# A change to a kernel

A Trainium2 kernel in Tile. Each change is traced through the code before it is run; then its result is given, and at the end why.

## The inputs

From the reference program:

~~~python
kernel_name = 'mk_gnn_resnorm_d1_gnn_r8_2b60a8'
~~~

The reference program's inputs, by name, type and shape:

~~~text
x: float32 [1250, 512]
src: int32 [40000]
dst: int32 [40000]
edge_attr_3: float32 [40000, 3]
edge_weight: float32 [40000]
L0_gnn_W1: float32 [128, 128]
L0_gnn_b1: float32 [128]
L0_gnn_W2: float32 [20, 384]
L0_gnn_b2: float32 [384]
L0_gnn_W3: float32 [128, 384]
L0_gnn_b3: float32 [384]
L0_gnn_U: float32 [128, 128]
L0_gnn_V: float32 [128, 128]
L0_gnn_Wu1: float32 [256, 128]
L0_gnn_bu1: float32 [128]
L0_gnn_Wu2: float32 [128, 384]
L0_gnn_bu2: float32 [384]
~~~

## The kernel

This version passes the check below. Parts that the changes do not touch are left out, as marked.

~~~python
import itertools
import math
from contextlib import ExitStack
import numpy as np
import concourse.bass as bass
import concourse.tile as tile
from concourse import mybir
from concourse._compat import with_exitstack
F32 = mybir.dt.float32
F16 = mybir.dt.float16
BF16 = mybir.dt.bfloat16
F32R = mybir.dt.float32r
# ... lines 13 to 16 left out
PSUM = bass.MemoryType.PSUM
P = 128
C = 128
V = 3 * C
R_CUT = 1.4415
N_RBF = 20
# ... lines 23 to 26 left out
FEAT = 32
BIAS_ROWS = 65
CARRY = 4
CHUNK = 512
TPC = CHUNK // P
CPG = 4
SHARE = 16
MARGIN = 8
WIN = SHARE + 2 * MARGIN
GSPAN = CPG * SHARE
REACH = GSPAN - SHARE + WIN
KEPT = P - 2 * MARGIN
# ... lines 39 to 44 stand in the diff
LAG = 2
def by_component(ap):
# ... lines 47 to 71 left out
):
    nc = tc.nc
    n_nodes, width = x.shape
    n_edges = src.shape[0]
    NB = -(-n_nodes // P)
    tail = n_nodes - (NB - 1) * P
    NCH = -(-n_edges // CHUNK)
    NGR = -(-NCH // CPG)
    NCP = NGR * CPG
    sh = Shared()
# ... lines 82 to 87 stand in the diff
    fields = ctx.enter_context(tc.tile_pool(name="fields", bufs=1))
    sh.counts = fields.tile([P, NB, NGR * GSPAN + REACH - GSPAN], F16, name="counts")
    edges = sh.counts.rearrange("s a n -> s (a n)")[:NCP, : 10 * CHUNK].bitcast(F32)
    sh.att_r, sh.src_r, sh.wgt_r = (
        edges[:, a * CHUNK : (a + n) * CHUNK] for a, n in ((0, 3), (3, 1), (4, 1))
    )
    front_scope = ctx.enter_context(ExitStack())
    front = front_scope.enter_context(tc.tile_pool(name="front", bufs=1))
# ... lines 96 to 108 left out
    def numbers(shape, pattern, base, step, name):
        t = const.tile(shape, F32, name=name)
        nc.gpsimd.iota(
            t, pattern=pattern, base=base, channel_multiplier=step,
# ... lines 113 to 120 stand in the diff
    nc.vector.memset(ones, 1.0)
    warm = const.tile([P, 1], F32, name="warm")
    nc.vector.memset(warm, 0.0)
    def keep_warm(n):
        idle = ps_front.tile([P, 4 * P], F32, name="pp", bufs=4)
        for _ in range(n):
            nc.tensor.matmul(idle[:, :P], ones, ones, start=True, stop=True)
# ... lines 128 to 134 stand in the diff
    nc.vector.memset(sh.xt[:MARGIN, 0, :], 0.0)
    inside = SHARE * (NCP - 1) - MARGIN
    assert all(0 <= inside - (SHARE * c - MARGIN) < WIN for c in range(full, NCP))
    dst_r = front.tile([NCP, CHUNK], I32, name="dst_r")
    nc.gpsimd.memset(dst_r[unfilled:, :], inside)
    diff = front.tile([P, P], I32)
# ... lines 141 to 148 stand in the diff
    ]
    def load_inner(engine, cols, b0):
        load_nodes(engine, sh, sh.xt, b0, min(b0 + 4, NB - 1), cols)
    def load_outer(engine, cols):
        for b in (0, NB - 1):
# ... lines 154 to 160 stand in the diff
        load_inner(nc.gpsimd, slice(0, V), b0)
    load_outer(nc.gpsimd, slice(0, V))
    sh.b1_sb = load(nc.sync, b1.rearrange("(p o) -> p o", o=1), [C, 1], "b1_sb")
# ... lines 164 to 170 stand in the diff
    ident = const.tile([P, P], F32)
    nc.vector.tensor_scalar(ident, diff, 0.0, None, op0=ALU.is_equal)
    sh.ones_r = const.tile([BIAS_ROWS, P], BF16, name="ones_r")
# ... lines 174 to 178 left out
    w2_sb = const.tile([P, V + CARRY], F32)
# ... lines 180 to 183 left out
    place = front.tile([P, 3], F32)
# ... lines 185 to 206 left out
    sh.w2_sb = w2_sb
    sh.b3, sh.bu2 = b3, bu2
    nc.gpsimd.tensor_scalar(half_n, half_n, 0.5, None, op0=ALU.mult)
    sh.sel = const.tile([P, 2, P], F32, name="sel")
    for k in range(2):
        nc.gpsimd.tensor_scalar(sh.sel[:, k, :], lane, place[:, k : k + 1], None, op0=ALU.is_equal)
    sh.number = const.tile([P, 2 * P], F16, name="number")
    nc.gpsimd.iota(
        sh.number, pattern=[[1, 2 * P]], base=0, channel_multiplier=0,
        allow_small_or_imprecise_dtypes=True,
    )
    sh.basis = const.tile([P, TPC * CPG, FEAT], F32, name="basis")
    nc.gpsimd.memset(sh.basis[:, :, N_RBF:], 0.0)
    nc.gpsimd.memset(sh.basis[:, :, N_RBF], 1.0)
    sh.node_x = const.tile([P, width], F32, name="node_x")
    nc.gpsimd.memset(sh.node_x, 0.0)
    nc.gpsimd.memset(sh.att_r[unfilled:, :], 0.0)
    sh.shifts = const.tile([P, 16], F32, name="shifts")
    for k, shift in enumerate((MAGIC, -MAGIC, NORM, -0.5 + 0.5 / LOW, -0.5 + 0.5 / P)):
        nc.gpsimd.memset(sh.shifts[:, k : k + 1], shift)
    sh.ones, sh.ident, sh.lane, sh.part, sh.half_n = ones, ident, lane, part, half_n
    sh.carried = fields.tile([P, NGR, TPC * CPG, CARRY], F32, name="carried")
    sh.attr, sh.local = sh.carried[:, :, :, :3], sh.carried[:, :, :, 3]
    sh.weight = fields.tile([P, NGR, TPC * CPG], F32, name="weight")
    sh.src_i = fields.tile([P, NGR, TPC * CPG], I32, name="src_i")
    sh.src_f = fields.tile([P, NGR, TPC * CPG], F32, name="src_f")
    sh.table1 = tc.dram_tile([NB * P, V + 2 * C], F32, name="table1")
    sh.table2 = tc.dram_tile([NB * P, width], F32, name="table2")
# ... lines 235 to 244 left out
    sh.turn_tiles = turn_tiles
    sh.h_t = const.tile([C, NB * P], F32, name="h_t")
# ... lines 247 to 256 left out
        step = blocks[1] - blocks[0]
        hp = ps_front.tile([C, 4 * P], F32, name="pp", bufs=4)[:, : len(blocks) * P]
        nc.tensor.matmul(hp, sh.w1_sb, s_t, start=True, stop=True)
# ... lines 260 to 263 left out
    sh.bias = const.tile([BIAS_ROWS, V + 2 * C], BF16, name="bias")
# ... lines 265 to 271 left out
    sh.part_bias = part_bias
    places_of_rows = {
        b: sh.rooms[room][:, k, :]
        for room, blocks in enumerate(((1, 2, 3, 4), (5, 6, 7, 8), (0, 9)))
# ... lines 276 to 290 left out
    nc.gpsimd.tensor_scalar(sh.src_r, sh.src_r.bitcast(I32), float(MARGIN), None, op0=ALU.add)
    ends = front.tile([NCP, 2], F32)
# ... lines 293 to 339 left out
    sh.u_sb = load(nc.sync, u, [C, C], "u_sb")
    sh.v_sb = load(nc.sync, v, [C, C], "v_sb")
    sh.wu1_sb = load(nc.sync, wu1.rearrange("(h p) f -> p h f", p=C), [C, 2, C], "wu1_sb")
    sh.bu1_sb = load(nc.sync, bu1.rearrange("(p o) -> p o", o=1), [C, 1], "bu1_sb")
    sh.wu2_sb = load(
        nc.sync, wu2.rearrange("p (h c) -> p h c", c=C)[:, first_last, :], [C, 2, C], "wu2_sb"
    )
# ... lines 347 to 358 left out
def load_nodes(engine, sh, to, first, end, cols, at=0):
# ... lines 360 to 399 left out
def second_table(tc, sh):
    nc = tc.nc
    NB, width, x1, ident = sh.NB, sh.width, sh.x1, sh.ident
    with tc.tile_pool(name="upd1", bufs=1) as one, tc.tile_pool(
        name="upd2", bufs=1
    ) as two, tc.tile_pool(name="ps_upd", bufs=1, space=PSUM) as ps_upd:
# ... lines 406 to 486 left out
def first_table(tc, sh):
    nc = tc.nc
    NB = sh.NB
    with tc.tile_pool(name="node1", bufs=1) as one, tc.tile_pool(
        name="node2", bufs=2
    ) as two, tc.tile_pool(name="ps_node", bufs=2, space=PSUM) as ps_node:
# ... lines 493 to 517 left out
def windowed(tc, sh):
    nc = tc.nc
    NB, NGR, NCH, width = sh.NB, sh.NGR, sh.NCH, sh.width
# ... lines 521 to 523 left out
    BANK = 512
    EPG = TPC * CPG
    CASTS = 2
# ... lines 527 to 530 left out
    def lanes(g, i, j):
        c = g * CPG + j
        if c >= NCH:
            return 0
        n = CHUNK if c < NCH - 1 else last_rows
# ... lines 536 to 541 stand in the diff
        out = []
        for j in tiles(g, i):
            if out and lanes(g, i, out[-1][-1]) == lanes(g, i, j):
                out[-1].append(j)
# ... lines 546 to 551 stand in the diff
        return max(i for i in range(TPC) if lanes(g, i, j))
# ... lines 553 to 556 left out
    with tc.tile_pool(
        name="msg", bufs=4
# ... lines 559 to 567 stand in the diff
        ratio = pool.tile([P, NE], F32, name="ratio", bufs=1)
# ... lines 569 to 612 left out
        def work():
            return ps_work.tile([P, BANK], F32, name="work")
# ... lines 615 to 641 stand in the diff
            if part == 0:
                share = ratio[:, g * EPG : (g + n) * EPG].rearrange("p (g t) -> p g t", t=EPG)
                nc.vector.tensor_mul(
                    turn[:, :n], share[:, :, :, None].to_broadcast(shape),
                    halves[-1][:, None, None, :].to_broadcast(shape),
                )
            elif part in (1, 2):
                for k in range(part - 1, min(part, n)):
                    cols = slice(k * N_RBF * EPG, (k + 1) * N_RBF * EPG)
# ... lines 651 to 659 left out
        halves, fading = [sh.half_n], {0: fade[:, :EPG]}
        def spare_columns(links):
            spare = links[:, PARTS * REACH :]
# ... lines 663 to 666 left out
        def bring_fades(g):
# ... lines 668 to 671 left out
        def make_basis(g):
# ... lines 673 to 681 left out
        def turn_basis(g):
            tp = work()
            for i in range(TPC):
                nc.tensor.transpose(
                    tp[:, i * P : (i + 1) * P],
                    basis[:, i * CPG : (i + 1) * CPG, :].rearrange("p t f -> p (t f)"), ident,
# ... lines 688 to 726 stand in the diff
            onehots[t] = pool.tile([P, CPG, P], F16, name="one", bufs=3)
            for j in tiles(g, i):
                e = g * EPG + i * CPG + j
# ... lines 730 to 732 left out
        def mark_sources(t):
            g, i = batches[t]
            for j in tiles(g, i):
                e = g * EPG + i * CPG + j
                one = onehots[t][:, j, :]
                nc.scalar.activation(
# ... lines 739 to 745 stand in the diff
            of = factor_banks.enter_context(tc.tile_pool(name=name, bufs=1, space=PSUM))
# ... lines 747 to 779 stand in the diff
            for js, n, m in runs(g, i):
                e = g * EPG + i * CPG + js.start
                shape = [m, n, PARTS * WIN // 2, 2]
                nc.vector.tensor_tensor(
                    pair[:m, js, :].rearrange("p t (l h) -> p t l h", h=2),
                    number[:m, : PARTS * WIN].rearrange("p (l h) -> p l h", h=2)[
                        :, None
                    ].to_broadcast(shape),
                    column[:m, e : e + n, None, :].to_broadcast(shape),
                    op=ALU.is_equal,
                )
            pairs[t] = pair
        def add_messages(t):
# ... lines 793 to 809 stand in the diff
        def count_links(t):
            g, i = batches[t]
            if i == 0:
                adjs[g] = all_links
            adj, one, pair, js = adjs[g], onehots.pop(t), pairs.pop(t), tiles(g, i)
            to = adj[:, : PARTS * REACH].rearrange("s (p n) -> s p n", n=REACH)
            if i == 0 and g:
                nc.tensor.matmul(
                    to[:, :, : REACH - GSPAN], ident, passed.pop(g),
                    start=True, stop=False, skip_group_check=True,
                )
            for j in js:
                m = lanes(g, i, j)
                at = j * SHARE
                nc.tensor.matmul(
                    to[:, :, at : at + WIN], one[:m, j, :],
                    pair[:m, j, :].rearrange("e (p n) -> e p n", n=WIN),
                    start=(i == 0 and j == js[0] and g == 0), stop=(i == last_tile(g, j)),
                    skip_group_check=True,
                )
        def close_group(g):
            agg, rows = aggs.pop(g), group_rows(g)
# ... lines 832 to 844 left out
        def clear_unused(g):
            rows = group_rows(g)
# ... lines 847 to 871 left out
        x1s = {}
        blks = {}
# ... lines 874 to 880 stand in the diff
            )
        node_x = sh.node_x
        def fetch_nodes(b):
            rows = sh.n_nodes + MARGIN - b * P
            nc.gpsimd.memset(node_x[rows // 32 * 32 :, :], 0.0)
            load_nodes(nc.sync, sh, node_x[:, None, :], b, b + 1, slice(0, width), b)
        QUARTER = P // 4
        def fetch_part(b, k):
            low, high, node = places(sh, b)
            first, end = max(low, k * QUARTER), min(high, (k + 1) * QUARTER)
# ... lines 891 to 899 left out
        def keep_part(b, k):
            rows = slice(k * QUARTER, (k + 1) * QUARTER)
# ... lines 902 to 914 left out
        def keep_rest(b):
            both = sh.h_t[:, :width]
# ... lines 917 to 922 left out
            tp = work() if b < NB - 1 else ps_sum.tile([P, width], F32, name="agg")
# ... lines 924 to 930 left out
        def times_u(b):
# ... lines 932 to 938 left out
            nc.scalar.copy(vu, vu_p[:, :V])
# ... lines 940 to 946 stand in the diff
                )
            square = pool.tile([P, V], F32, name="square", bufs=1)
            nc.scalar.activation(square, vv_p[:, :V], AF.Square)
            vv = vv_p[:, :V]
# ... lines 951 to 954 left out
        def over_parts(out, flat, first):
            parts = flat.rearrange("p (c k) -> p k c", k=3)
# ... lines 957 to 1041 left out
        def dot_row(b):
# ... lines 1043 to 1050 left out
            nc.vector.tensor_mul(prod, x1s[b][:, :V], vv)
            upd[b] = [h_t, prod]
        def end_row(b):
# ... lines 1054 to 1064 stand in the diff
                nc.vector.tensor_add(s, prod, h_t[:, :C])
                return
            sp = work()
            layer(sp[:, :C], h_t, 1, False)
            over_parts(sp[:, :C], prod, False)
# ... lines 1070 to 1080 stand in the diff
        out_banks = {}
        def accumulator(b):
            if b in in_factors:
                return out_banks[b][:, 0, :]
# ... lines 1085 to 1091 stand in the diff
        def rows_from(ap, first, n):
            return ap[first * P : (first + n) * P, :].rearrange("(n p) f -> p n f", p=P)
# ... lines 1094 to 1111 left out
        def behind_rows(made):
            if ended:
                tc.add_manual_dep(
                    made.ins, ended[0].ins.name, sync,
                    reason="so that DVE ends the last rows with no other engine at its ports",
# ... lines 1117 to 1123 stand in the diff
                view = counts[:, begin:end, b * P : (b + wide) * P]
                if wide > 1:
                    assert end == begin + 1
                    view = view.rearrange("s a (b n) -> s (a b) n", n=P)
                cast = copy(to[:, n : n + m, :], view)
                behind_rows(cast)
                for k in range(m):
                    casts[(begin, b + k) if wide > 1 else (begin + k, b)] = to[:, n + k, :]
                n += m
        def products(acc, b, first, end, start, stop):
# ... lines 1134 to 1154 stand in the diff
                rest[b] = to
        def store_begun(chain, to):
            n = row_order.index(chain)
            nc.sync.dma_start(spilled[n * P : (n + 1) * P, :], to)
        def join_rest(chain):
# ... lines 1160 to 1164 left out
        def add_out(b, first, end):
            new = b not in accs
# ... lines 1167 to 1195 left out
        def store_out(b, queue, cols=slice(0, width)):
# ... lines 1197 to 1202 left out
        last_step = {}
        for t, (g, _) in enumerate(batches):
            last_step[g] = t
        first, early, late, dve, mid, amid = {}, {}, {}, {}, {}, {}
        def at(when, step, rank, fn, *args):
            when.setdefault(step, []).append((rank, fn, args))
        for g in range(NGR):
            end = last_step[g] + 1
# ... lines 1211 to 1218 left out
        for t in range(NT):
            if t + 1 < NT:
                at(first, t, 9, distances, t + 1)
                at(early, t, 5, mark_sources, t + 1)
# ... lines 1223 to 1238 stand in the diff
            begin = last_step[2 * b + 1] + 1
            begins.append(begin)
            if b < NB - 1:
                assert begin == 8 * b + 8
# ... lines 1243 to 1290 left out
            when, step, rank = last
            if begin + step < NT:
                ends[b] = end = begin + step
                at(when, end, rank, end_row, b)
                parts = (first, end + 1, 2), (dve, end + 1, 6)
            else:
                ends[b] = end = begin + step
                at(when, end, rank, end_row, b)
                parts = ((dve, end - 1, 2),)
            if b == NB - 3:
                parts = parts[0], (dve, NT - 1, 5)
            if b == NB - 2:
# ... lines 1303 to 1351 stand in the diff
        at(dve, NT - 4, 2, load_rest)
        for step, first_row in (NT - 2, 0), (NT - 1, 5):
            at(dve, step, 8, load_begun, first_row)
        for when, step, rank, bs in ((dve, NT + 1, 10, (0, 1)), (first, ends[NB - 1], 8, (2, 3))):
            at(when, step, rank, add_begun, bs)
        old = NB - 1
        units = [
# ... lines 1359 to 1363 left out
        spare = (
# ... lines 1365 to 1368 left out
        for when, step, n in spare:
# ... lines 1370 to 1372 left out
        copy = nc.gpsimd.tensor_copy
# ... lines 1374 to 1377 left out
        for when, step, rank, bs in (
            (dve, NT - 2, 9, (1, 2, 0)), (dve, NT - 2, 9, (3, 5)), (first, ends[NB - 1], 0, (6, 4)),
            (first, ends[NB - 1], 9, (old,)), (first, ends[NB - 1], 11, (old - 1,)),
        ):
# ... lines 1382 to 1384 left out
        def run(when, step):
            for _, fn, args in sorted(when.get(step, []), key=lambda task: task[0]):
                fn(*args)
# ... lines 1388 to 1400 left out
        def turn_attr(k, tp):
            sh.turn_tiles(tp, att_r, k, 3, sh.attr[:, :, :, k])
# ... lines 1403 to 1410 left out
        make_turns(0, 1, 3)
        make_basis(0)
        for _ in by_low:
            pass
# ... lines 1415 to 1437 stand in the diff
        three = node_x.rearrange("(r q) f -> r q f", q=32)[:3, 0, :]
        for h in range(2):
            nc.sync.dma_start(
                three[:, h * C : (h + 1) * C],
                sh.bu2.rearrange("(h o c) -> h o c", o=1, c=C)[2 * h].to_broadcast([3, C]),
            )
# ... lines 1444 to 1484 stand in the diff
        out_behind = {0: (3, 5, 6), 1: (4, 7)}
        kept_sums = {
            old: [(out_banks[1][:, 0, :], slice(0, width))],
            old - 1: [
# ... lines 1489 to 1492 left out
        def sum_on(b, first):
            for acc, cols in kept_sums[b]:
                nc.scalar.copy(acc, rest[b][:, cols])
            for acc, cols in kept_sums[b]:
# ... lines 1497 to 1503 stand in the diff
            n = len(kept_sums[b])
            stats = pool.tile([P, 2, 6], F32, name="stats_of_sums")[:, :n, :]
            for h, (acc, _) in enumerate(kept_sums[b]):
                nc.vector.bn_stats(stats[:, h, :], acc)
# ... lines 1508 to 1542 left out
def _general(ctx, tc, sh):
    nc = tc.nc
    n_edges, width, NB = sh.n_edges, sh.width, sh.NB
    lane, ident = sh.lane, sh.ident
    nc.vector.memset(sh.xt[:, NB - 1, :], 0.0)
    nc.scalar.dma_start(
# ... lines 1549 to 1554 stand in the diff
    NG = n_edges // (GROUP * P) + NB
    NT = NG * GROUP
    edges = ctx.enter_context(tc.tile_pool(name="edges", bufs=1))
    sh.bu2_sb = edges.tile([P, 2, C], F32, name="bu2_sb")
    for h, first in ((0, 0), (1, 2 * C)):
# ... lines 1560 to 1579 left out
    before = edges.tile([P, P], F32)
    diff = sort_pool.tile([P, P], I32)
    nc.gpsimd.iota(diff, pattern=[[1, P]], base=0, channel_multiplier=-1)
    nc.vector.tensor_scalar(before, diff, 0.0, None, op0=ALU.is_gt)
# ... lines 1584 to 1594 left out
    slots = edges.tile([P, NT, REC], F32)
# ... lines 1596 to 1620 left out
    end = edges.tile([P, NB], F32)
    first = sort_pool.tile([EP, NB], F32)
    with tc.tile_pool(name="ps_sort", bufs=1, space=PSUM) as ps_sort:
# ... lines 1624 to 1645 left out
    slot = sort_pool.tile([EP, EJ], F32)
# ... lines 1647 to 1654 left out
    nc.vector.scalar_tensor_tensor(row_i, lane_i, float(NT), tile_i, op0=ALU.mult, op1=ALU.add)
# ... lines 1656 to 1675 left out
    nc.vector.tensor_scalar(last_i, last_f, sh.part, None, op0=ALU.add)
# ... lines 1677 to 1679 left out
    for st in scatters:
        tc.add_manual_dep(got.ins, st.ins.name, sync, reason="it reads all edges' records")
    src_i = edges.tile([P, NT], I32)
# ... lines 1683 to 1688 left out
    with tc.tile_pool(name="rbf", bufs=2) as rbf:
# ... lines 1690 to 1695 left out
        hots, aggs = {}, {}
# ... lines 1697 to 1704 left out
        for step in range(NT + LAG):
            t = step
            if t < NT:
                rows_t = pool.tile([P, wide], F32, name="rows_t", bufs=3)
# ... lines 1709 to 1715 left out
                hots[t] = pool.tile([P, P], F32, name="hot", bufs=4)
# ... lines 1717 to 1721 left out
                    aggs[g] = ps_agg.tile([P, width], F32, name="agg")
# ... lines 1723 to 1729 left out
            block = pool.tile([P, width], F32, name="block", bufs=4)
# ... lines 1731 to 1737 left out
    with tc.tile_pool(name="msg", bufs=4) as pool, tc.tile_pool(
        name="ps_agg", bufs=2, space=PSUM
    ) as ps_agg, tc.tile_pool(name="ps_eb", bufs=4, space=PSUM) as ps_eb, tc.tile_pool(
        name="ps_bt", bufs=2, space=PSUM
    ) as ps_bt, tc.manual_schedule():
        basis_t, ebs, msgs = {}, {}, {}
# ... lines 1744 to 1750 left out
        def edge_factors(t):
            g, i = divmod(t, GROUP)
            if i == 0 and g + 1 < NG:
                turn_basis(g + 1)
            ebs[t] = ps_eb.tile([P, V], F32, name="eb")
            rows = slice(i * FEAT, i * FEAT + N_RBF + 1)
            nc.tensor.matmul(
                ebs[t], basis_t[g][rows, :], sh.w2_sb[rows, :V], start=True, stop=True
            )
# ... lines 1760 to 1763 left out
            msg = pool.tile([P, V + 2 * C], F32, name="msg")
# ... lines 1765 to 1793 left out
    with tc.tile_pool(name="fin", bufs=3) as pool, tc.tile_pool(
        name="ps_fin", bufs=2, space=PSUM
    ) as ps_agg:
# ... lines 1797 to 1802 left out
        rows_of = {}
# ... lines 1804 to 1824 left out
    for i, (shape, dtype) in enumerate(_OUTS):
# ... lines 1826 to 1834 left out
~~~

## The check

Each version is built for the chip and then run in the instruction-level simulator with its race detector on. The run must end, and the outputs must be finite and agree with the reference within bounds. A version can fail by a data race, a semaphore race, a deadlock, NaN or inf, wrong values, a read of memory that it has not written, or a refusal by the build. The simulator fills memory that was never written with NaN and refuses most reads of bytes that still belong to an earlier tile. Tile gives a tile its slot at its first write; tiles of one tag take their slots in the order in which the code first writes them, while other ready work may be reordered; a deadlock over slots is found when the kernel is built.

## Change 1, to the kernel above

~~~diff
--- before.py
+++ after.py
@@ -39,6 +39,7 @@
 LOW = 256
 PARTS = 5
 PACK = 4096.0
+PACK_OF = 5
 REC = 8
 GROUP = 4
 LEAD = 3
@@ -82,6 +83,7 @@
     sh.x, sh.src, sh.dst, sh.edge_attr, sh.edge_weight, sh.out = (
         x, src, dst, edge_attr, edge_weight, out,
     )
+    sh.w1, sh.w3 = w1, w3
     sh.n_nodes, sh.width, sh.n_edges, sh.NB, sh.tail = n_nodes, width, n_edges, NB, tail
     sh.NCH, sh.NGR, sh.NCP = NCH, NGR, NCP
     const = ctx.enter_context(tc.tile_pool(name="const", bufs=1))
@@ -113,8 +115,8 @@
             allow_small_or_imprecise_dtypes=True,
         )
         return t
-    def load(engine, ap, shape, name):
-        t = const.tile(shape, F32, name=name)
+    def load(engine, ap, shape, name, pool=const):
+        t = pool.tile(shape, F32, name=name)
         engine.dma_start(t, ap)
         return t
     ones = const.tile([P, P], F32)
@@ -128,7 +130,10 @@
     keep_warm(8)
     bias_f = front.tile([BIAS_ROWS - 1 + 32, V], F32, name="bias_f")
     nc.vector.memset(bias_f, 0.0)
-    sh.nodes = const.tile([P, NB * width], F32, name="nodes")
+    size = CPG * (V + 2 * C)
+    both = const.tile([P, 5 * size], F32, name="both")
+    sh.more, sh.nodes = both[:, : 3 * size], both[:, 3 * size :]
+    sh.slots = both.rearrange("p (t f) -> p t f", f=V + 2 * C)
     sh.xt = sh.nodes.rearrange("p (b f) -> p b f", f=width)
     last = n_nodes + MARGIN - (NB - 1) * P
     nc.vector.memset(sh.xt[last // 32 * 32 :, NB - 1, :], 0.0)
@@ -141,8 +146,6 @@
     nc.gpsimd.iota(diff, pattern=[[1, P]], base=0, channel_multiplier=-1)
     part = numbers([P, 1], [[0, 1]], 0, 1, "part")
     nc.gpsimd.memset(sh.src_r[unfilled:, :], 0.0)
-    size = CPG * (V + 2 * C)
-    sh.more = const.tile([P, 3 * size], F32, name="more")
     sh.rooms = [
         t[:, k * size : (k + 1) * size].rearrange("p (t f) -> p t f", t=CPG)
         for t, n in ((sh.more, 3), (sh.nodes, 2)) for k in range(n)
@@ -154,7 +157,7 @@
             load_nodes(engine, sh, sh.xt, b, b + 1, cols)
     of_s = slice(V, width)
     load_inner(nc.scalar, of_s, 1)
-    sh.w1_sb = load(nc.sync, w1, [C, C], "w1_sb")
+    sh.w1_sb = load(nc.sync, w1, [C, C], "w1_sb", front)
     load_inner(nc.scalar, of_s, 5)
     nc.scalar.activation(warm, warm, AF.Silu)
     for b0 in (1, 5):
@@ -164,7 +167,7 @@
     first_last = slice(0, 3, 2)
     three = bias_f.rearrange("(r q) f -> r q f", q=32)[:, 0, :]
     nc.sync.dma_start(three, b3.rearrange("(o f) -> o f", o=1).to_broadcast([3, V]))
-    sh.w3_sb = load(nc.sync, w3, [C, V], "w3_sb")
+    sh.w3_sb = load(nc.sync, w3, [C, V], "w3_sb", front)
     load_outer(nc.sync, of_s)
     load_edges(dst_r, dst)
     load_edges(sh.src_r.bitcast(I32), src)
@@ -536,6 +539,7 @@
         return max(0, min(P, n - i * P))
     batches = [(g, i) for g in range(NGR) for i in range(TPC) if lanes(g, i, 0)]
     NT = len(batches)
+    SHORT = 4
     def tiles(g, i):
         return [j for j in range(CPG) if lanes(g, i, j)]
     def runs(g, i):
@@ -546,6 +550,30 @@
             else:
                 out.append([j])
         return [(slice(js[0], js[-1] + 1), len(js), lanes(g, i, js[0])) for js in out]
+    tile_order = [(t, j) for t in range(NT) for j in tiles(*batches[t])]
+    place_of = {at: n for n, at in enumerate(tile_order)}
+    joint = place_of[NT - SHORT - 1, 0]
+    assert joint % PACK_OF == 0 and len(tile_order) - joint <= 16
+    packs = [list(range(n, n + PACK_OF)) for n in range(0, joint, PACK_OF)]
+    packs += [[place_of[t, j] for j in tiles(*batches[t])] for t in range(NT - SHORT - 1, NT)]
+    NK = len(packs)
+    pack_of = {n: (k, ns.index(n)) for k, ns in enumerate(packs) for n in ns}
+    def lanes_of(n):
+        t, j = tile_order[n]
+        return lanes(*batches[t], j)
+    def pack_runs(k):
+        out = []
+        for q, n in enumerate(packs[k]):
+            if out and lanes_of(packs[k][out[-1][-1]]) == lanes_of(n):
+                out[-1].append(q)
+            else:
+                out.append([q])
+        return [
+            (slice(qs[0], qs[-1] + 1), len(qs), lanes_of(packs[k][qs[0]])) for qs in out
+        ]
+    def step_of(s):
+        return -(-4 * s // 5) if s < NT - SHORT else s - NT + NK
+    assert step_of(NT - SHORT - 1) == NK - SHORT - 1
     def group_rows(g):
         return max(j + 1 for j in range(CPG) if lanes(g, 0, j)) * WIN
     def last_tile(g, j):
@@ -559,9 +587,24 @@
     ) as pool, tc.manual_schedule(), ExitStack() as banks:
         number = sh.number
         turn = pool.tile([P, 2, EPG, N_RBF], F32, name="turn", bufs=1)
+        late_rows = NB - 2
         upper, lower = (
-            pool.tile([P, NB, width], F32R, name=name, bufs=1) for name in ("upper", "lower")
+            pool.tile([P, late_rows, width], F32R, name=name, bufs=1) for name in ("upper", "lower")
         )
+        upper, lower = ([t[:, b, :] for b in range(late_rows)] for t in (upper, lower))
+        of_spare = ExitStack()
+        banks.push(of_spare)
+        last_casts = []
+        spare_slots = of_spare.enter_context(tc.tile_pool(name="spare", bufs=1)).tile(
+            [P, PACK_OF, V + 2 * C], F32, name="spare_slots"
+        )
+        def late_homes():
+            of_spare.close()
+            late_pool = of_spare.enter_context(tc.tile_pool(name="late", bufs=1))
+            for parts, name in (upper, "upper_late"), (lower, "lower_late"):
+                t = late_pool.tile([P, NB - late_rows, width], F32R, name=name)
+                parts.extend(t[:, k, :] for k in range(NB - late_rows))
+            last_casts.append(late_pool.tile([P, NB + 2, P], F32R, name="cast_last"))
         NE = NGR * EPG
         every = sh.weight.rearrange("p g t -> p (g t)")
         inv = pool.tile([P, V], F32, name="vv", bufs=1)[:, :NE]
@@ -615,27 +658,36 @@
         rows_of, msgs, onehots, turned, hots, spread = {}, {}, {}, {}, {}, {}
         aggs, adjs, pairs = {}, {}, {}
         sync = mybir.DependencyInfo(mybir.DependencyClass.Sync, mybir.DependencyReason.DATA)
-        rooms = itertools.cycle(sh.rooms)
-        def gather(t, behind=None):
-            g, i = batches[t]
-            rows_t = next(rooms)
-            for j in tiles(g, i):
-                n = lanes(g, i, j)
+        rooms = iter((sh.rooms[4], sh.rooms[0], sh.rooms[1]))
+        def place(k):
+            n = packs[k][0]
+            if n >= joint:
+                first, t = n - joint, sh.slots
+            else:
+                room = k % PACK_OF
+                first, t = (0, spare_slots) if room == PACK_OF - 1 else (room * PACK_OF, sh.slots)
+            return t[:, first : first + len(packs[k]), :]
+        def gather(k, behind=None):
+            rows_k = place(k)
+            for q, n in enumerate(packs[k]):
+                t, j = tile_order[n]
+                g, i = batches[t]
+                m = lanes(g, i, j)
                 got = nc.gpsimd.indirect_dma_start(
-                    out=rows_t[:n, j, :],
+                    out=rows_k[:m, q, :],
                     out_offset=None,
                     in_=sh.table1,
                     in_offset=bass.IndirectOffsetOnAxis(
-                        ap=sh.src_i[:n, g, i * CPG + j : i * CPG + j + 1], axis=0
+                        ap=sh.src_i[:m, g, i * CPG + j : i * CPG + j + 1], axis=0
                     ),
                 )
-                if behind is not None and j == 0:
+                if behind is not None and q == 0:
                     tc.add_manual_dep(
                         got.ins, behind.ins.name, sync,
                         reason="so that rows come while PE is ahead of DVE",
                     )
-            clear_rest(t, rows_t, nc.gpsimd)
-            rows_of[t] = rows_t
+            clear_rest(k, rows_k, nc.gpsimd)
+            rows_of[k] = rows_k
         def make_turns(g, n, part):
             shape = [P, n, EPG, N_RBF]
             args = turn[:, :n].rearrange("p g t n -> p (g t n)")
@@ -688,39 +740,37 @@
                 )
             turned[g] = pool.tile([P, TPC, P], F32, name="basis_t", bufs=2)
             nc.scalar.copy(turned[g].rearrange("p i e -> p (i e)"), tp)
-        def clear_rest(t, tile, engine=nc.vector):
-            g, i = batches[t]
-            for j in tiles(g, i):
-                m = lanes(g, i, j)
+        def clear_rest(k, tile, engine=nc.vector):
+            for q, n in enumerate(packs[k]):
+                m = lanes_of(n)
                 if m < P:
-                    engine.memset(tile[m:, j], 0.0)
-        def carried(t, js, m):
-            g, i = batches[t]
-            if g == 0:
-                return sh.carried[:m, g, i * CPG + js.start : i * CPG + js.stop, :]
-            return factors_of(t, js)[:m, :, V : V + CARRY]
-        def make_hot(t):
-            g, i = batches[t]
-            hots[t] = pool.tile([P, CPG, WIN], F32, name="hot", bufs=3)
-            spread[t] = pool.tile([P, CPG, 3, WIN], F32, name="spread", bufs=3)
-            clear_rest(t, hots[t])
-            clear_rest(t, spread[t])
-            for js, n, m in runs(g, i):
+                    engine.memset(tile[m:, q], 0.0)
+        kept_apart = sh.carried.rearrange("p g t c -> p (g t) c")
+        def carried(k, qs, m):
+            first = packs[k][0]
+            if first < EPG:
+                return kept_apart[:m, first + qs.start : first + qs.stop, :]
+            return factors_of(k, qs)[:m, :, V : V + CARRY]
+        def make_hot(k):
+            hots[k] = pool.tile([P, PACK_OF, WIN], F32, name="hot", bufs=3)
+            spread[k] = pool.tile([P, PACK_OF, 3, WIN], F32, name="spread", bufs=3)
+            clear_rest(k, hots[k])
+            clear_rest(k, spread[k])
+            for qs, n, m in pack_runs(k):
                 shape = [m, n, WIN]
                 nc.vector.tensor_tensor(
-                    hots[t][:m, js, :],
+                    hots[k][:m, qs, :],
                     lane[:m, None, :WIN].to_broadcast(shape),
-                    carried(t, js, m)[:, :, 3:].to_broadcast(shape),
+                    carried(k, qs, m)[:, :, 3:].to_broadcast(shape),
                     op=ALU.is_equal,
                 )
-        def make_spread(t):
-            g, i = batches[t]
-            for js, n, m in runs(g, i):
+        def make_spread(k):
+            for qs, n, m in pack_runs(k):
                 shape = [m, n, 3, WIN]
                 nc.vector.tensor_mul(
-                    spread[t][:m, js],
-                    hots[t][:m, js, None, :].to_broadcast(shape),
-                    carried(t, js, m)[:, :, :3, None].to_broadcast(shape),
+                    spread[k][:m, qs],
+                    hots[k][:m, qs, None, :].to_broadcast(shape),
+                    carried(k, qs, m)[:, :, :3, None].to_broadcast(shape),
                 )
         def distances(t):
             g, i = batches[t]
@@ -739,7 +789,7 @@
                     one, one, AF.Relu, scale=less[:, e : e + 1], bias=worth[:, e : e + 1]
                 )
         factor_banks = ExitStack()
-        made_in = {}
+        made_in, ps_late = {}, []
         def new_banks(name, sizes):
             factor_banks.close()
             banks.push(factor_banks)
@@ -747,33 +797,31 @@
             return [
                 of.tile([P, n, BANK], F32, name=f"{name}_{k}") for k, n in enumerate(sizes)
             ]
-        def factors_of(t, js):
-            return made_in[t][:, js]
-        def edge_factors(t):
-            g, i = batches[t]
-            for j in tiles(g, i):
+        def factors_of(k, qs):
+            return made_in[k][:, qs]
+        def edge_factors(k):
+            for q, n in enumerate(packs[k]):
+                t, j = tile_order[n]
+                g, i = batches[t]
                 rows = slice(j * FEAT, j * FEAT + N_RBF + 1 + CARRY)
                 made = nc.tensor.matmul(
-                    made_in[t][:, j, : V + CARRY], turned[g][rows, i, :], sh.w2_sb[rows, :],
+                    made_in[k][:, q, : V + CARRY], turned[g][rows, i, :], sh.w2_sb[rows, :],
                     start=True, stop=True,
                 )
             return made
-        def messages(t):
-            g, i = batches[t]
-            msg = rows_of.pop(t)
-            for js, n, m in runs(g, i):
-                nc.vector.tensor_mul(msg[:m, js, V:], msg[:m, js, V:], factors_of(t, js)[:m, :, C:V])
-            for js, n, m in runs(g, i):
+        def messages(k):
+            msg = rows_of.pop(k)
+            for qs, n, m in pack_runs(k):
+                nc.vector.tensor_mul(msg[:m, qs, V:], msg[:m, qs, V:], factors_of(k, qs)[:m, :, C:V])
+            for qs, n, m in pack_runs(k):
                 nc.vector.tensor_mul(
-                    msg[:m, js, :V].rearrange("p t (k c) -> p t k c", k=3),
-                    msg[:m, js, :V].rearrange("p t (k c) -> p t k c", k=3),
-                    factors_of(t, js)[:m, :, None, :C].to_broadcast([m, n, 3, C]),
-                )
-            make_hot(t)
-            make_spread(t)
-            run(amid, t)
-            make_pair(t)
-            msgs[t] = msg
+                    msg[:m, qs, :V].rearrange("p t (k c) -> p t k c", k=3),
+                    msg[:m, qs, :V].rearrange("p t (k c) -> p t k c", k=3),
+                    factors_of(k, qs)[:m, :, None, :C].to_broadcast([m, n, 3, C]),
+                )
+            make_hot(k)
+            make_spread(k)
+            msgs[k] = msg
         def make_pair(t):
             g, i = batches[t]
             pair = pool.tile([P, CPG, PARTS * WIN], F16, name="pair", bufs=2)
@@ -793,17 +841,19 @@
             g, i = batches[t]
             if i == 0:
                 aggs[g] = ps_sum.tile([P, width], F32, name="agg")
-            agg, msg, js = aggs[g], msgs.pop(t), tiles(g, i)
+            agg, js = aggs[g], tiles(g, i)
             for j in js:
+                k, q = pack_of[place_of[t, j]]
                 nc.tensor.matmul(
-                    agg[j * WIN : (j + 1) * WIN, :], hots[t][:, j, :],
-                    msg[:, j, :width], start=(i == 0), stop=False, skip_group_check=True,
+                    agg[j * WIN : (j + 1) * WIN, :], hots[k][:, q, :],
+                    msgs[k][:, q, :width], start=(i == 0), stop=False, skip_group_check=True,
                 )
             for c in range(3):
                 for j in js:
+                    k, q = pack_of[place_of[t, j]]
                     nc.tensor.matmul(
                         agg[j * WIN : (j + 1) * WIN, c * C : (c + 1) * C],
-                        spread[t][:, j, c, :], msg[:, j, width:],
+                        spread[k][:, q, c, :], msgs[k][:, q, width:],
                         start=False, stop=(i == last_tile(g, j) and c == 2),
                         skip_group_check=True,
                     )
@@ -874,7 +924,7 @@
         def sum_block(b, k):
             if k == 0:
                 blks[b] = (
-                    work() if b < NB - 1 else ps_sum.tile([P, BANK], F32, name="begun")
+                    work() if b < NB - 1 else ps_late[0].tile([P, BANK], F32, name="begun")
                 )
             nc.tensor.matmul(
                 blks[b], sh.sel[:, k, :], sums.pop(2 * b + k), start=(k == 0), stop=(k == 1)
@@ -940,7 +990,7 @@
             upd[b].insert(1, vu)
         def times_uv(b):
             x_t = upd[b][0]
-            vv_p = work() if b < NB - 1 else ps_sum.tile([P, BANK], F32, name="begun")
+            vv_p = work() if b < NB - 1 else ps_late[0].tile([P, BANK], F32, name="begun")
             for i in range(3):
                 nc.tensor.matmul(
                     vv_p[:, i * C : (i + 1) * C], x_t[:, i, :], uv_sb, start=True, stop=True,
@@ -1054,11 +1104,11 @@
             h_t, prod = upd.pop(b)
             s = x1s[b][:, V:]
             if b == NB - 1:
-                for to in upper[:, b, V:], s:
+                for to in upper[b][:, V:], s:
                     nc.vector.tensor_add(to, prod, h_t)
                 part_row(b, 1)
                 ended.append(
-                    nc.vector.tensor_sub(lower[:, b, V:], s, upper[:, b, V:].bitcast(F32))
+                    nc.vector.tensor_sub(lower[b][:, V:], s, upper[b][:, V:].bitcast(F32))
                 )
                 return
             if b == NB - 2:
@@ -1070,11 +1120,11 @@
             nc.scalar.copy(x1s[b][:, V:], sp[:, :C])
         def part_row(b, k):
             cols = slice(0, width if b < NB - 1 else V)
-            to = upper[:, b, cols]
+            to = upper[b][:, cols]
             if k == 0:
                 nc.scalar.copy(to, x1s[b][:, cols])
             else:
-                nc.vector.tensor_sub(lower[:, b, cols], x1s[b][:, cols], to.bitcast(F32))
+                nc.vector.tensor_sub(lower[b][:, cols], x1s[b][:, cols], to.bitcast(F32))
         accs, rest, ended = {}, {}, []
         KEPT_APART = 4
         in_factors = (1, 3, 5, 2)
@@ -1085,7 +1135,7 @@
             if b == NB - 1:
                 return work()
             name = {0: "agg", 7: "agg", 6: "adj", 8: "adj", 4: "begun"}[b]
-            return ps_sum.tile([P, width], F32, name=name)
+            return (ps_late[0] if b == 4 else ps_sum).tile([P, width], F32, name=name)
         def five_rows():
             to = next(rooms)
             return to.rearrange("p h f -> p (h f)").rearrange("p (n f) -> p n f", f=width)
@@ -1117,7 +1167,10 @@
                 )
         casts = {}
         def cast_counts(copy, name, bufs, size, blocks):
-            to = pool.tile([P, size, P], F32R, name=name, bufs=bufs)
+            if name == "cast_last":
+                [to] = last_casts
+            else:
+                to = pool.tile([P, size, P], F32R, name=name, bufs=bufs)
             n = 0
             for begin, end, b, wide in blocks:
                 m = (end - begin) * wide
@@ -1134,21 +1187,19 @@
             for a in range(first, end):
                 for k, rows in enumerate((upper, lower)):
                     nc.tensor.matmul(
-                        acc, casts[a, b], rows[:, a, :],
+                        acc, casts[a, b], rows[a],
                         start=(start and a == first and k == 0),
                         stop=(stop and a == end - 1 and k == 1),
                     )
         begun, partial = {}, {}
-        def begin_out(chain, a):
+        def begin_out(chain):
             b, begin, end = chain
-            if a == begin:
-                accs[b] = ps_sum.tile([P, BANK], F32, name="begun")
-            products(accs[b], b, a, a + 1, a == begin, a == end - 1)
-            if a == end - 1 and b < NB - 2:
-                copy_begun(b, chain)
-        def copy_begun(b, chain=None):
+            acc = work()
+            products(acc, b, begin, end, True, True)
+            copy_begun(b, acc, chain)
+        def copy_begun(b, acc, chain=None):
             to = pool.tile([P, width], F32, name="begun", bufs=1)
-            nc.scalar.copy(to, accs.pop(b))
+            nc.scalar.copy(to, acc)
             if b < KEPT_APART:
                 store_begun(chain, to)
             else:
@@ -1223,16 +1274,19 @@
         for g in range(1, NGR, 2):
             base, n = 4 * g - 4, min(2, NGR - g)
             if base:
-                at(amid, base - 3, 4, make_turns, g, n, 0)
+                at(amid, base - 5, 4, make_turns, g, n, 0)
+                at(dve, base - 4, 5, make_turns, g, n, 1)
+                at(dve, base - 3, 6, make_turns, g, n, 2)
+                at(early, base - 2, 5.5, make_turns, g, n, 3)
+                at(amid, base - 1, 5, make_basis, g)
+                at(first, base, 1, turn_basis, g)
             else:
-                at(dve, 0, 4, make_turns, g, n, 0)
-            at(dve, max(0, base - 2), 5, make_turns, g, n, 1)
-            at(dve, base - 1 if base else 1, 6, make_turns, g, n, 2)
-            at(*((early, base + 1, 5.5) if base else (dve, 1, 7)), make_turns, g, n, 3)
-            at(amid, base + 2, 5, make_basis, g)
-            at(first, base + 3, 1, turn_basis, g)
+                for piece in range(4):
+                    at(dve, 0, 4 + piece, make_turns, g, n, piece)
+                at(amid, 1, 5, make_basis, g)
+                at(first, 2, 1, turn_basis, g)
             if n > 1:
-                at(dve, base + 3, 4, make_basis, g + 1)
+                at(dve, base + 2, 4, make_basis, g + 1)
                 at(early, base + 5, 1, turn_basis, g + 1)
         begins, ends = [], {}
         for b in range(NB):
@@ -1303,49 +1357,31 @@
                 parts = (early, NT, 0.5), (dve, NT, 7)
             for k, (when, step, rank) in enumerate(parts):
                 at(when, step, rank, part_row, b, k)
-        chains = (
-            (0, 0, 4), (4, 0, 4), (5, 0, 5), (2, 0, 5), (3, 0, 4), (1, 0, 6),
-            (6, 0, 6), (7, 0, 7), (3, 4, 7), (0, 4, 7),
-        )
-        row_order = sorted(chains)
+        steps_of = {
+            (4, 0, 4): 46, (0, 0, 4): 48, (3, 0, 4): 51, (5, 0, 5): 53, (2, 0, 5): 56,
+            (6, 0, 6): 61, (1, 0, 6): 63, (7, 0, 7): 71, (0, 4, 7): 70, (3, 4, 7): 68,
+        }
+        row_order = sorted(steps_of)
         assert len(row_order) == 10
-        for b, _, end in sorted(chains):
+        for b, _, end in row_order:
             begun[b] = end
-        units = [(chain, a) for chain in chains for a in range(*chain[1:])]
-        slots = (
-            (0, early), (0, late), (1, late), (2, early), (2, late), (3, early), (3, late),
-            (4, early), (4, late), (5, late), (6, late), (7, early), (7, late), (7, late),
-        )
-        after = 0
-        free_slots = [(8 * c + step, when) for c in range(3, NB) for step, when in slots]
-        for chain, a in units:
-            ready = max(ends[a] + 2, last_step[2 * chain[0] + 1] + 3, after)
-            while free_slots[0][0] < ready:
-                free_slots.pop(0)
-            step, when = free_slots.pop(0)
-            if a == chain[1]:
-                block = (a, chain[2], chain[0], 1)
-                at(dve, step - 1, 9, cast_counts, nc.scalar.copy, "cast", CASTS, NB - 1, [block])
-            at(when, step, 8, begin_out, chain, a)
-            after = step
-            if a == chain[2] - 1:
-                after = step + 1
-                if chain[0] >= KEPT_APART:
-                    join = after + (after % 8 == 1)
-                    assert 4 <= join - last_step[2 * chain[0] + 1] <= 11
-                    at(dve, join, 1, join_rest, chain)
+        for chain, step in steps_of.items():
+            b, begin, end = chain
+            assert step >= max(ends[end - 1] + 2, last_step[2 * b + 1] + 3)
+            block = [(begin, end, b, 1)]
+            at(dve, step - 1, 9, cast_counts, nc.scalar.copy, "cast", CASTS, NB - 1, block)
+            at(early, step, 8, begin_out, chain)
+            if b >= KEPT_APART:
+                join = step + 1 + (step % 8 == 0)
+                assert 4 <= join - last_step[2 * b + 1] <= 11
+                at(dve, join, 1, join_rest, chain)
         last_chain = (NB - 2, 0, 5)
         begun[NB - 2] = 5
-        assert after < NT - 5
         at(
             dve, NT - 7, 9, cast_counts, nc.scalar.copy, "cast", CASTS, NB - 1,
             [(0, 5, NB - 2, 1)],
         )
-        for a, (step, when) in enumerate(
-            ((NT - 6, early),) * 3 + ((NT - 5, early), (NT - 4, early))
-        ):
-            at(when, step, 9, begin_out, last_chain, a)
-        at(early, NT - 2, 7, copy_begun, NB - 2)
+        at(late, NT - 5, 9, begin_out, last_chain)
         at(dve, NT - 2, 10, join_kept, NB - 2)
         at(early, NT, 0.6, ready_root)
         at(early, NT - 3, 7, ready_curve)
@@ -1415,23 +1451,21 @@
         next(by_half)
         ps_work = banks.enter_context(tc.tile_pool(name="ps_work", bufs=1, space=PSUM))
         ps_sum = banks.enter_context(tc.tile_pool(name="ps_sum", bufs=1, space=PSUM))
-        [eb] = new_banks("eb", [CPG])
-        made_in.update({t: eb for t in range(NT - 3)})
+        [eb] = new_banks("eb", [PACK_OF])
+        made_in.update({k: eb for k in range(NK - 3)})
         turn_basis(0)
         for _ in by_half:
             pass
         fades(slice(EPG, NE))
         split_sources()
         all_links = ps_sum.tile([P, BANK], F32, name="adj")
+        for k in range(3):
+            to = (ps_sum.tile([P, BANK], F32, name="agg"), work(), all_links)[k]
+            turn_attr(k, to.rearrange("p (i e) -> p i e", i=TPC))
         fades_at = spare_columns(all_links)
-        for k in range(3):
-            to = (
-                ps_sum.tile([P, BANK], F32, name=("agg", "begun")[k]) if k < 2 else work()
-            )
-            turn_attr(k, to.rearrange("p (i e) -> p i e", i=TPC))
         bring_fades(1)
         for g in range(1 + FADES, NGR, FADES):
-            at(early, 4 * g - 4, 0.05, bring_fades, g)
+            at(early, 4 * g - 6, 0.05, bring_fades, g)
         distances(0)
         mark_sources(0)
         at(dve, 6, 9, nc.vector.memset, sums[1][P - WIN :, :], 0.0)
@@ -1444,41 +1478,53 @@
         at(dve, 4, 9, sh.part_bias, nc.vector, node_x[:, : 2 * C], slice(V, V + 2 * C))
         at(dve, 4, 9.1, nc.vector.memset, node_x[:MARGIN, : 2 * C], 0.0)
         ahead = 3
-        for t in range(ahead - 1):
-            gather(t)
+        for k in range(ahead - 1):
+            gather(k)
         gather(ahead - 1, edge_factors(0))
         behind = set(amid) - {last + 1 for last in last_step.values()}
-        for t in range(max(*first, *early, *late, *dve, *mid) + 1):
-            if t < NT:
-                messages(t)
-            if t == NT - 4:
-                assert all(len(tiles(*batches[u])) == CPG // 2 for u in range(NT - 3, NT))
-                made_in[NT - 3], made_in[NT - 2] = new_banks("halves", [CPG // 2] * 2)
-                made_in[NT - 1] = made_in[NT - 3]
-            if t == NT - 1:
+        begun_steps = set()
+        for s in range(max(*first, *early, *late, *dve, *mid) + 1):
+            k = step_of(s)
+            new = k not in begun_steps
+            begun_steps.add(k)
+            if new and k < NK:
+                messages(k)
+            if s < NT:
+                run(amid, s)
+                make_pair(s)
+            if s == NT - SHORT:
+                late_homes()
+                assert all(len(packs[n]) == CPG // 2 for n in range(NK - 3, NK))
+                factor_banks.close()
+                ps_late.append(
+                    banks.enter_context(tc.tile_pool(name="ps_late", bufs=1, space=PSUM))
+                )
+                made_in[NK - 3], made_in[NK - 2] = new_banks("halves", [CPG // 2] * 2)
+                made_in[NK - 1] = made_in[NK - 3]
+            if s == NT - 1:
                 out_banks.update(zip(in_factors, new_banks("out", [1] * CPG), strict=True))
-            run(first, t)
-            if 1 <= t <= NT:
-                add_messages(t - 1)
-                if t not in behind:
-                    count_links(t - 1)
-            run(early, t)
-            if t + 1 < NT - 2:
-                made = edge_factors(t + 1)
-            if t + 1 in (NT - 3, NT - 2):
-                edge_factors(t + 2)
-            if t + ahead < NT:
-                gather(t + ahead, made if t + ahead < NT - 2 else None)
-            if t in behind:
-                count_links(t - 1)
-            run(mid, t)
-            run(late, t)
-            run(dve, t)
+            run(first, s)
+            if 1 <= s <= NT:
+                add_messages(s - 1)
+                if s not in behind:
+                    count_links(s - 1)
+            run(early, s)
+            if new and k + 1 < NK - 2:
+                made = edge_factors(k + 1)
+            if new and k + 1 in (NK - 3, NK - 2):
+                edge_factors(k + 2)
+            if new and k + ahead < NK:
+                gather(k + ahead, made if k + ahead < NK - 2 else None)
+            if s in behind:
+                count_links(s - 1)
+            run(mid, s)
+            run(late, s)
+            run(dve, s)
         soon_out = 0, 1, 2
         for k, rows in enumerate((upper, lower)):
             for b in soon_out:
                 nc.tensor.matmul(
-                    accs[b], casts[old, b], rows[:, old, :], start=False, stop=(k == 1)
+                    accs[b], casts[old, b], rows[old], start=False, stop=(k == 1)
                 )
         order = (0, 1, 2, 3, 5, 6, 4, 7, old, old - 1)
         first_out = {b: begun.get(b, 0) for b in (4, 6, 7, old - 1)} | {3: old, 5: old}
@@ -1497,7 +1543,7 @@
                 for a in range(first, NB):
                     for k, rows in enumerate((upper, lower)):
                         nc.tensor.matmul(
-                            acc, casts[a, b], rows[:, a, cols], start=False,
+                            acc, casts[a, b], rows[a][:, cols], start=False,
                             stop=(a == NB - 1 and k == 1), skip_group_check=True,
                         )
         def moments_of(b):
@@ -1549,6 +1595,11 @@
         sh.xt[:, : NB - 1, :], sh.x[: (NB - 1) * P, :].rearrange("(b p) f -> p b f", p=P)
     )
     nc.scalar.dma_start(sh.xt[: sh.tail, NB - 1, :], sh.x[(NB - 1) * P :, :])
+    weights = ctx.enter_context(tc.tile_pool(name="weights", bufs=1))
+    sh.w1_sb = weights.tile([C, C], F32, name="w1_again")
+    sh.w3_sb = weights.tile([C, V], F32, name="w3_again")
+    nc.sync.dma_start(sh.w1_sb, sh.w1)
+    nc.sync.dma_start(sh.w3_sb, sh.w3)
     first_table(tc, sh)
     EP = max(p for p in range(1, P + 1) if n_edges % p == 0)
     EJ = n_edges // EP
~~~

### Trace

1. The diff, hunk by hunk.
   - `PACK_OF = 5` is new, and `sh.w1`, `sh.w3` keep the DRAM handles.
   - `load` takes a pool. `w1_sb` and `w3_sb` move from `const` to `front`.
   - `sh.nodes` and `sh.more` become views of one tile `both`, and `sh.slots` is a third view.
   - Batches of 4 edge tiles are regrouped into packs of 5: gather, hot, spread, factors and messages.
   - `upper` and `lower` become lists whose last two rows live in a late pool that replaces `spare_slots`. `cast_last` moves there too.
   - PSUM: `eb` takes 5 banks, and `begun` leaves `ps_sum` for a late pool `ps_late`.
   - Chains of output products run whole in `work()` at fixed steps.
   - Turns, basis and fades come earlier, and attributes turn through `all_links`.
   - The main loop maps step `s` to pack `k`. `_general` reloads w1 and w3.

2. Sizes. `places_of_rows` names blocks 0 to 9, so NB = 10, and `x` gives width = 512. The printed schedule (`begin == 8 * b + 8`, two tiles in the last batches) fits NGR = 20 and NT = 80. Then `joint` = 4·75 = 300, divisible by 5, and 4 + 3 + 3·2 = 13 tiles remain, within 16. There are 60 packs of five and then 4, 3, 2, 2, 2, so NK = 65. `step_of(75)` = 60 = NK-SHORT-1, so the assertions hold.

3. Do the views agree? `size` = 4·640 = 2560 and `both` holds 12800 elements, i.e. 20 slots of 640. `more` is slots 0 to 11. `nodes` is slots 12 to 19, 5120 = 10·512 elements. All views share one tile, so dependencies are tracked by overlap.

4. Is every pack ready when used? At step s, `add_messages(s-1)` reads tiles up to 4s-1, and messages exist through pack ceil(4s/5). s=1 reads tiles 0..3 (pack 0). s=5 has k=4, not new, and reads tiles 16..19 (pack 3). s=76 reads pack 60, made at s=74. s=77 reads pack 61, made at s=76. Each is present.

5. Can a gather overwrite a pack still needed? `gather(k+3)` reuses the room of pack k-2, whose last tile is 5k-6, at most 4s-2. `add_messages(s-1)` is already emitted for it. At the tail, pack 60 goes to slots 0..3 (room 0, pack 55 gone). Pack 61 takes slots 4 to 6, pack 62 takes 7 and 8, and pack 64 takes 11 and 12 (pack 57 gone). Hot and spread have 3 buffers: pack k-3 ends at tile 5k-11, at most 4s-7, and tiles through 4s-5 are already consumed.

6. `five_rows` draws from three rooms. At NT-4 = 76 it gets slots 16..19, last held by pack 58, consumed at s=74. At 78 it gets slots 0..3, pack 60, consumed at 76. At 79 it gets slots 4..7, packs 61 and 62, consumed at 77 and 78. The three printed calls match the three items.

7. `spare_slots` closes at s=76. Its last pack is 59, tiles 295..299, used last by `add_messages(74)` at s=75. Rows 8 and 9 of `upper` are appended then, and products before that use a below 8. The printed `part_row` for NB-2 starts at NT. The late pool takes 8192 + 6144 = 14336 bytes, exactly what left `pool`. Hot and spread add 384 + 1152 = 1536 bytes, while `const` lost 2048. In the front phase `front` gains what `const` loses.

8. PSUM banks. The Trainium skill's PSUM page gives 8 banks. Main phase: work 1, agg 1, adj 1, eb 5, total 8. From s=76: work, agg, adj, begun 1, halves 4, total 8; then out 4. `factor_banks` closes before `ps_late` opens, so the stack order holds. `messages(61)`, the last reader of `eb`, precedes the close. `edge_factors(62)` and `(63)` follow it. Pack 64 reuses the half of 62 after `messages(62)` at s=77.

9. Are turned bases early enough? Pack 3 includes tile 16, so `edge_factors(3)` at s=2 needs `turned[1]`. The turns run at dve 0, the basis at amid 1, and `turn_basis(1)` at first 2, ahead of it. For g=3, pack 9 (tiles 45..49) is made at s=9 and the turn is at 8. For even g=2, the turn is at early 5 and the need is at s=6. Basis g+1 is made at dve base+2, after the turn at base. The next turns begin at base+3, after that basis. `turned` has 2 slots: g=3 replaces g=1, whose last factors (pack 6) are issued at s=6.

10. Carried columns. Pack 3 has first = 15 < 16 and reads `kept_apart` entries 15..19, crossing into group 1. Index n equals g·16+i·4+j there. `turn_attr` fills all groups. The fill of `sh.local` is left out. Pack 4 starts at tile 20 and takes group 1's carried factors.

11. Fades. `bring_fades` moves to 4g-6, inside a group that is being accumulated in the adj bank. Would it clear bits? By the PSUM page of the Trainium skill, a matmul with `first_mm` clears the whole bank's bits on the quadrants that it writes, while ScalarE or VectorE writes leave them. The body is left out. The need is met in order: fades at 4g-6, basis at 4g-5. `turn_attr` into `all_links` comes before `fades_at` is written, and group 0's first link matmul restarts the bank. The `agg` and `work` tiles made in the tuple and not written take no slot.

12. Chains in `work()`. The bank has one slot, and `vv_p` takes it in `times_uv`; its last reader is left out. A chain placed while it is held would wait until it is free, and under `manual_schedule` would deadlock if what frees it is written behind the chain on an engine that the chain holds up. The row steps are left out. The chains at 46, 48, 51, 53, 56 and so on write and copy in one call, so they hold nothing themselves. Joins lie 8, 7, 7 and 9 steps after `last_step`, within 4..11. Casts come one step ahead with two buffers.

13. w1 and w3. The front phase uses `sh.w1_sb` before `front` closes. `_general` loads both again before `first_table`. A later windowed use is not printed.

14. Weighing. No printed line gives a fault. The riskiest new access is the late pool over `spare_slots`, closed by `if s == NT - SHORT`, one step after pack 59's last read. The remaining risks are the single work slot and the fades in the adj bank, both resting on unprinted lines. The forecast is a pass.

Verdict before the run: it passes the check (chance of passing: 73 in 100).

### Result

The version passed the check. It also gave the right result on a Trainium2 chip.

## Why change 1 passed

A near version deadlocked:

~~~text
DeadlockException: Deadlock detected!
Tile begun_3560 (needed by I-3561, InstTensorCopy from kernel.py::1198) is waiting for a slot of tag 'begun' (without tag= or offset=, a tile's tag is its name) of pool 'msg' (bufs=1); all of that tag's slots are held by begun_3486.
Tile work_3587 (needed by I-3588, InstMatmult from kernel.py::1043) is waiting for a slot of tag 'work' (without tag= or offset=, a tile's tag is its name) of pool 'ps_work' (bufs=1); all of that tag's slots are held by work_3551.
If the tiles on a line above must be live at the same time, raise bufs= for their tag or give some of them another tag.
  line 1877, in kernel: with tile.TileContext(nc) as tc:
~~~

From that version to this one (the hunks that bear on the fault; 3 others are left out):

~~~diff
--- before.py
+++ after.py
@@ -1355,6 +1359,6 @@
                 at(when, step, rank, part_row, b, k)
         steps_of = {
-            (4, 0, 4): 46, (0, 0, 4): 47, (3, 0, 4): 51, (5, 0, 5): 53, (2, 0, 5): 56,
-            (6, 0, 6): 61, (1, 0, 6): 63, (7, 0, 7): 71, (0, 4, 7): 72, (3, 4, 7): 73,
+            (4, 0, 4): 46, (0, 0, 4): 48, (3, 0, 4): 51, (5, 0, 5): 53, (2, 0, 5): 56,
+            (6, 0, 6): 61, (1, 0, 6): 63, (7, 0, 7): 71, (0, 4, 7): 70, (3, 4, 7): 68,
         }
         row_order = sorted(steps_of)
~~~

The tight place is the row of output chains. `begin_out` takes `acc = work()`, multiplies, and in the same call `copy_begun` moves it into `pool.tile([P, width], F32, name="begun", bufs=1)`. So `work` is free again only once `begun` is.

For the chains of `steps_of` with b >= `KEPT_APART` the slot is held until `join_rest`, placed in `dve` at `step + 1 + (step % 8 == 0)`, while the chains of `steps_of` run in `early`, ahead of `dve` in each step. The near version had (4, 0, 4) at 46 with its join in `dve` of 47, and (0, 0, 4) in `early` of 47. It also had (7, 0, 7) at 71 with its join in `dve` of 72, and (0, 4, 7) in `early` of 72.

In either pair the second copy waits for `begun` and its product keeps `work`. The message adds a matmul that waits for `work`; its line is left out here, so that it is written before the join is inferred. Which pair it names is not shown; likely one of these two.

The passing `steps_of` puts (0, 0, 4) at 48, after the join in 47, and (0, 4, 7), (3, 4, 7) at 70 and 68, ahead of chain 7, leaving no chain between 71 and its join. The rule, slots of one tag in writing order, is the task's; the holder comes from the message.

The trace in hindsight. The forecast was right, but its weighing did not close the real risk. Step 12 saw the single `work` slot and missed `begun` with `bufs=1`.

False there: the chains "write and copy in one call, so they hold nothing themselves". Each holds `work` until its copy gets the `begun` slot, and chains 4, 5, 6 and 7 hold `begun` to their joins at 47, 54, 62 and 72.

Steps 10, 11 and 12 rested partly on left-out lines: the fill of `sh.local`, `bring_fades`, and the row steps. Step 7's "exactly what left `pool`" needs the old size of `cast_last`, which is not printed. The pass settles the doubts about `vv_p` and fades for this input; `_general` was likely not run.

To carry over. When work in a fixed schedule is moved to new steps, list for each single-buffer tag the step and rank of its release and of the next first write, including a staging tile that a PSUM evacuation must obtain before its bank is freed.
